# A change to a kernel

A Trainium2 kernel in raw Bass. Each change is traced through the code before it is run; then its result is given, and at the end why.

## The inputs

From the reference program:

~~~python
kernel_name = 'mk_adaln_d2_jaxref_r8_2cc54f'
~~~

The reference program's inputs, by name, type and shape:

~~~text
L0_attn_x: float32 [16, 256, 128]
L0_attn_Wq: float32 [128, 128]
L0_attn_Wv: float32 [128, 128]
L0_attn_Wc: float32 [128, 128]
L0_attn_Wp1: float32 [128, 128]
L0_attn_Wp2: float32 [128, 128]
L0_attn_identity: float32 [128]
L0_ffn_Wqkv: float32 [6, 128, 3072]
L0_ffn_q_scale: float32 [6, 64]
L0_ffn_k_scale: float32 [6, 64]
L0_ffn_Wo: float32 [6, 1024, 128]
L0_ffn_ln_g: float32 [6, 128]
L0_ffn_ln_b: float32 [6, 128]
L0_ffn_W1: float32 [6, 128, 682]
L0_ffn_b1: float32 [6, 682]
L0_ffn_W2: float32 [6, 341, 128]
L0_ffn_b2: float32 [6, 128]
L0_c: float32 [16, 128]
L0_wmod: float32 [128, 768]
L1_attn_wqkv: float32 [128, 144]
L1_attn_bqkv: float32 [144]
L1_attn_w_attn_out: float32 [128, 128]
L1_attn_b_attn_out: float32 [128]
L1_attn_w_in: float32 [128, 512]
L1_attn_conv_w: float32 [256, 4]
L1_attn_conv_b: float32 [256]
L1_attn_w_xproj: float32 [256, 40]
L1_attn_w_dt: float32 [8, 256]
L1_attn_b_dt: float32 [256]
L1_attn_A_log: float32 [256, 16]
L1_attn_Dp: float32 [256]
L1_attn_w_out: float32 [256, 128]
L1_ffn_router_w: float32 [128, 16]
L1_ffn_wg_r: float32 [16, 128, 32]
L1_ffn_wu_r: float32 [16, 128, 32]
L1_ffn_wd_r: float32 [16, 32, 128]
L1_ffn_wg_s: float32 [2, 128, 64]
L1_ffn_wu_s: float32 [2, 128, 64]
L1_ffn_wd_s: float32 [2, 64, 128]
L1_c: float32 [16, 128]
L1_wmod: float32 [128, 768]
~~~

## The kernel

This version passes the check below. Parts that the changes do not touch are left out, as marked.

~~~python
from contextlib import ExitStack
import numpy as np
import concourse.bass as bass
from concourse import mybir
ALU = mybir.AluOpType
ACT = mybir.ActivationFunctionType
AX = mybir.AxisListType
F32 = mybir.dt.float32
BF16 = mybir.dt.bfloat16
P = 128
B = 16
T = 256
# ... lines 13 to 17 left out
        self.nc, self.dram, self.out, self.ctx = nc, dram, out, ctx
    def sb(self, ctx, name, shape, dt=F32):
        return ctx.enter_context(self.nc.sbuf_tensor(name, shape, dt))
    def ps(self, ctx, name, shape, dt=F32):
        return ctx.enter_context(self.nc.psum_tensor(name, shape, dt))
def sems(nc, ctx, names):
    return [ctx.enter_context(nc.semaphore(n)) for n in names.split()]
def clear_released_semaphores(nc):
    ids = sorted(nc.released_uncleared_semaphores)
    nc.all_engine_barrier()
    first = ids[0]
    for this, after in zip(ids, ids[1:] + [None]):
        if after != this + 1:
            nc.gpsimd.sem_clear(range(first, this + 1))
            first = after
    nc.all_engine_barrier()
def setup_stage(k):
    nc, d = k.nc, k.dram
    with ExitStack() as ctx:
# ... lines 37 to 43 left out
        loaded, exped, siluing, silu_ready, mod_ready, gating, gate_ready = sems(
# ... lines 45 to 93 left out
def polar_schedule(low=1e-6):
    steps = []
# ... lines 96 to 104 left out
def polar_stage(k):
    nc, d = k.nc, k.dram
    steps = polar_schedule()
    with ExitStack() as ctx:
# ... lines 109 to 111 left out
        rows = k.sb(ctx, "polar_rows", [P, 2])
# ... lines 113 to 118 left out
        loaded, squared, rowed, summed, normed, scaled, gram, poly, next_x, next_t, stored = sems(
# ... lines 120 to 128 left out
        def _(act):
            act.wait_ge(summed, 1)
            nc.scalar.activation(norm[:, :], NN[:, :], ACT.Sqrt).then_inc(normed, 1)
            for n in range(len(steps)):
                act.wait_ge(next_x, n + 1)
                nc.scalar.activation(X[:, :, :], v(XN), ACT.Copy).then_inc(stored, 1)
        @block.vector
        def _(dve):
            nc.vector.memset(ones[:, :], 1.0).then_inc(squared, 1)
            dve.wait_ge(loaded, 64)
            nc.vector.tensor_tensor(sq[:, :, :], X[:, :, :], X[:, :, :], ALU.mult).then_inc(squared, 1)
            dve.wait_ge(squared, 2)
            nc.vector.tensor_reduce(rows[:, :], sq[:, :, :], AX.X, ALU.add).then_inc(rowed, 1)
# ... lines 142 to 147 left out
            last.then_inc(scaled, 1)
            for n, (a, b) in enumerate(steps):
# ... lines 150 to 159 left out
                nc.vector.tensor_copy(k.PT[:, :, :], v(TN)).then_inc(scaled, 1)
        @block.tensor
        def _(pe):
            pe.wait_ge(rowed, 1)
            nc.tensor.matmul(NN[:, :], ones[:, :], rows[:, :], start=True, stop=True).then_inc(summed, 1)
            for n in range(len(steps)):
                pe.wait_ge(scaled, n + 1)
                if n:
                    pe.wait_ge(stored, n)
# ... lines 169 to 178 left out
def rows_stage(k, which, pairs):
    nc = k.nc
    with ExitStack() as ctx:
        row_ps = k.ps(ctx, f"rows{which}_ps", [P, 2, 4, P])
        filled, copied = sems(nc, ctx, f"ro{which}_filled ro{which}_copied")
# ... lines 184 to 199 left out
def modulate_stage(k, which, xhat, scale_row, shift_row):
    nc = k.nc
    G = 4
    with ExitStack() as ctx:
        scaled, = sems(nc, ctx, f"mo{which}_scaled")
# ... lines 205 to 208 left out
        def _(dve):
            for i, g in enumerate(range(0, B, G)):
                nc.vector.tensor_tensor(h[:, g:g + G], h[:, g:g + G], wide(scale_row, g), ALU.mult).then_inc(scaled, 1)
                dve.wait_ge(scaled, i + 1)
                nc.vector.tensor_tensor(h[:, g:g + G], h[:, g:g + G], wide(shift_row, g), ALU.add)
def residual_stage(k, which, y, gate_row):
    nc = k.nc
    G = 4
    with ExitStack() as ctx:
        gated, = sems(nc, ctx, f"re{which}_gated")
# ... lines 219 to 232 left out
def norm_stage(k, which, xhat):
    nc = k.nc
    NG, G = 4, NT // 4
    with ExitStack() as ctx:
# ... lines 237 to 239 left out
        centred, squared, summed, meaned, rooted = sems(
# ... lines 241 to 254 left out
        def _(dve):
            for g in range(NG):
# ... lines 257 to 261 left out
                nc.vector.tensor_tensor(xhat[:, s, :], k.x[:, s, :], mean[:, s].unsqueeze(2).to_broadcast([P, G, P]),
                                        ALU.subtract).then_inc(centred, 1)
# ... lines 264 to 284 left out
def scan_stage(k, xhat, gate_row):
# ... lines 286 to 297 left out
    at = nup
# ... lines 299 to 307 left out
    with ExitStack() as ctx:
# ... lines 309 to 312 left out
        Wc = k.sb(ctx, "scan_WcT", [P, P])
# ... lines 314 to 327 left out
        (loaded, staged, turned, hT_ready, proj_ready, q_stored, v_stored, inited, z_ready, sq_ready, mean_ready,
         rinv_ready, combined, qv_ready, y_ready, gated, added, odds_moved, log_ready) = sems(
# ... lines 330 to 334 left out
        def _(sp):
            sp.dma_start(Wq[:, :], d["WqT"]).then_inc(loaded, 16)
            sp.dma_start(Wv[:, :], d["WvT"]).then_inc(loaded, 16)
            sp.dma_start(Wc[:, :], d["WcT"]).then_inc(loaded, 16)
            sp.dma_start(idn[:, :], d["L0_attn_identity"].rearrange("(p a) -> p a", a=1)).then_inc(loaded, 16)
# ... lines 340 to 346 left out
        def _(pe):
            for b in range(B):
# ... lines 349 to 355 left out
                pe.wait_ge(loaded, 64)
# ... lines 357 to 364 left out
            pe.wait_ge(inited, 3)
# ... lines 366 to 398 left out
        def _(act):
            nc.scalar.preload_act_table_set('natural_log_exp_and_others')
            for b in range(B):
# ... lines 402 to 407 left out
                nc.scalar.activation(vT[:, b, :], z_ps[:, b % 2, 0:T], ACT.Copy).then_inc(v_stored, 1)
# ... lines 409 to 418 left out
            act.wait_ge(inited, 3)
# ... lines 420 to 434 left out
        def _(dve):
            nc.vector.memset(avg[:, :], 1.0 / P).then_inc(inited, 1)
            nc.vector.memset(eps[:, :], 1e-8).then_inc(inited, 1)
            dve.wait_ge(loaded, 64)
            nc.vector.tensor_copy(E[:, 0, :], idn[:, 0:1].to_broadcast([P, B])).then_inc(inited, 1)
# ... lines 440 to 476 left out
DEPTH, HEADS, HD, WIN = 6, 16, 64, 32
INNER = HEADS * HD
FF = int(P * 4 * 2 / 3)
PAIRS = HEADS // 2
# ... lines 481 to 490 left out
    def __init__(self, nc, ctx, name, n=1):
        self.sem, self.n = ctx.enter_context(nc.semaphore(name)), n
    def at(self, u, j):
        return (u + 2) * self.n + j
# ... lines 495 to 498 left out
        self.I, self.k = I, k
# ... lines 500 to 528 left out
def fill_tables():
    count, first = 1, {}
# ... lines 531 to 539 left out
    count, last = start + here * (ROUNDS - 1), {}
# ... lines 541 to 560 left out
def transformer_stage(k, z):
    nc, d = k.nc, k.dram
    with ExitStack() as ctx:
        sb = lambda name, shape, dt=F32: k.sb(ctx, "tf_" + name, shape, dt)
# ... lines 565 to 613 left out
        ev = lambda name, n=1: Event(nc, ctx, "tf_" + name, n)
        consts, mults, zeroed, masks_ready, tabled, tables_saved, weights = sems(
            nc, ctx, "tf_consts tf_mults tf_zeroed tf_masks_ready tf_tabled tf_tables_saved tf_weights")
        filled, copied = sems(nc, ctx, "tf_filled tf_copied")
# ... lines 618 to 624 left out
        scored, maxed, centred, exped, den_sum, den_inv, prob_ready, o_copied, out_done, z_added = (
# ... lines 626 to 628 left out
        hidden, gelued, gated, y_done, y_added = ev("hidden", 3), ev("gelued", 3), ev("gated", 3), ev("y_done"), ev("y_added")
        block = ctx.enter_context(nc.Block())
        @block.sync
        def _(sp):
# ... lines 633 to 636 left out
            for l in range(DEPTH):
                sp.dma_start(mult[:, l, :, :], d["rope_scales"][l:l + 1, :, :].to_broadcast([P, 4, HD])).then_inc(mults, 16)
# ... lines 639 to 746 left out
        def _(pool):
# ... lines 748 to 760 left out
            def normalise(step, kind):
# ... lines 762 to 765 left out
                nc.gpsimd.tensor_tensor(v, v, rn[:, t, HEADS * kind:HEADS * (kind + 1)].unsqueeze(2)
                                        .to_broadcast([P, HEADS, HD]), ALU.mult).then_inc(normed.sem, 1)
# ... lines 768 to 794 left out
        def _(pe):
# ... lines 796 to 893 left out
            def output(step):
# ... lines 895 to 902 left out
                last.then_inc(out_done.sem, 1)
# ... lines 904 to 923 left out
            def narrow(step):
# ... lines 925 to 935 left out
                last.then_inc(y_done.sem, 1)
# ... lines 937 to 978 left out
        def _(act):
# ... lines 980 to 983 left out
            def copy_input(F, slot):
                act.wait_ge(filled, F + 1)
                nc.scalar.activation(xsT[:, slot, WIN:WIN + T], trans[:, 0, 0:T], ACT.Copy).then_inc(copied, 1)
# ... lines 987 to 1000 left out
            def copy_part(step, kind):
# ... lines 1002 to 1005 left out
                nc.scalar.activation(dst, src, ACT.Copy).then_inc(copied, 1)
# ... lines 1007 to 1011 left out
            def copy_probs(step):
                act.wait_ge(filled, place(step, "p") + 1)
                nc.scalar.activation(probT[:, step.t(3), :, :], flat2(trans).rearrange("p (a c) -> p a c", a=PAIRS),
                                     ACT.Copy).then_inc(copied, 1)
            def keep_out(step):
                act.wait_ge(pv_done.sem, pv_done.at(step.tile(3), 2))
                nc.scalar.activation(oT[:, step.t(3), :, :], flat2(mixed).rearrange("p (a c) -> p a c", a=PAIRS),
                                     ACT.Copy).then_inc(o_copied.sem, 1)
# ... lines 1020 to 1073 left out
        def _(dve):
# ... lines 1075 to 1127 left out
            def add_output(step):
                tau, t, unit = step.tile(4), step.t(4), step.unit(4)
                g, s = unit // 2, unit % 2 * 2 + t
                dve.wait_ge(out_done.sem, out_done.at(tau, 1))
# ... lines 1132 to 1154 left out
            def add_hidden(J, g):
                dve.wait_ge(y_done.sem, y_done.at(J, 1))
# ... lines 1157 to 1188 left out
QH, QD = 16, 8
QG, QS = 4, 4
# ... lines 1191 to 1203 left out
        self.I, self.k = I, k
# ... lines 1205 to 1218 left out
def mqa_stage(k, h):
# ... lines 1220 to 1222 left out
    with ExitStack() as ctx:
        sb = lambda name, shape, dt=F32: k.sb(ctx, "mq_" + name, shape, dt)
        Wq, Wk, Wv, Wout = sb("Wq", [P, QS, P]), sb("Wk", [P, P]), sb("Wv", [P, 32]), sb("Wout", [P, P])
# ... lines 1226 to 1246 left out
        ev = lambda name, n=1: Event(nc, ctx, "mq_" + name, n)
        loaded, inited, masked = sems(nc, ctx, "mq_loaded mq_inited mq_masked")
# ... lines 1249 to 1252 left out
        x_filled, qa_ready, ot_copied, back, inverted, o_ready, o_turned, oT_ready, y_done, y_added = (
            ev(n, TT) for n in "x_filled qa_ready ot_copied back inverted o_ready o_turned oT_ready y_done y_added".split())
        pv_done, kept, settled = ev("pv_done", 3), ev("kept", 4), ev("settled", 4)
        block = ctx.enter_context(nc.Block())
        @block.sync
        def _(sp):
            for e in hu_ready:
                e.start(sp)
            for dst, name in ((Wq[:, :, :], "mqa_Wq"), (Wk[:, :], "mqa_Wk"), (Wv[:, :], "mqa_Wv"),
                              (Wout[:, :], "L1_attn_w_attn_out"), (bq[:, :], "mqa_bq"), (bk[:, :], "mqa_bk"),
                              (bv[:, :], "mqa_bv"), (bout[:, :], "mqa_bout"), (mask32[:, :, :], "causal_mask")):
                sp.dma_start(dst, d[name]).then_inc(loaded, 16)
# ... lines 1265 to 1271 left out
        def _(pool):
            nc.gpsimd.memset(mx[:, :, :, :], 0.0).then_inc(inited, 1)
            nc.gpsimd.memset(ones[:, :], 1.0).then_inc(inited, 1)
            kept.start(pool)
            settled.start(pool)
            pool.wait_ge(loaded, 144)
            def keep(n, i, j):
# ... lines 1279 to 1283 left out
                nc.gpsimd.affine_select(heads, heads, pattern=[[0, 2 * QS], [1, P]], base=0, channel_multiplier=-1,
                                        compare_op=ALU.is_ge, fill=0.0).then_inc(kept.sem, 1)
# ... lines 1286 to 1293 left out
        def _(pe):
            for e in (f_filled, v_filled, scored, x_filled, e_filled, pv_done, back, o_turned, y_done):
                e.start(pe)
            pe.wait_ge(loaded, 144)
            pe.wait_ge(inited, 2)
            pe.wait_ge(masked, 2)
            def front(n, part):
# ... lines 1301 to 1306 left out
                else:
                    pe.wait_ge(f_copied.sem, f_copied.at(u, part))
# ... lines 1309 to 1358 left out
            def attend(n, lag, c):
# ... lines 1360 to 1362 left out
                else:
                    pe.wait_ge(kept.sem, kept.at(u, c + 2))
# ... lines 1365 to 1385 left out
            def output(n, t):
# ... lines 1387 to 1389 left out
                nc.tensor.matmul(back_ps[:, P:2 * P], ones[:, :], bout[:, :], start=False, stop=True).then_inc(y_done.sem, 1)
# ... lines 1391 to 1422 left out
        def _(act):
            for e in (f_copied, v_copied, exped, ot_copied, oT_ready):
                e.start(act)
            act.wait_ge(loaded, 144)
# ... lines 1427 to 1432 left out
            def front(n, part):
                u, p = n.unit(0), n.ring(0, 2)
                act.wait_ge(f_filled.sem, f_filled.at(u, part + 1))
# ... lines 1436 to 1451 left out
            def values(n):
# ... lines 1453 to 1456 left out
                nc.scalar.activation(V1[:, n.ring(1, 4), :, :], front_ps[:, 0:TT * 32].rearrange("p (t e) -> p t e", t=TT),
                                     ACT.Copy).then_inc(v_copied.sem, 1)
            def copy_product(n, lag, t):
# ... lines 1460 to 1462 left out
                nc.scalar.activation(OT[:, t, :], pv_ps[:, :], ACT.Copy).then_inc(ot_copied.sem, 1)
            def copy_out(n, lag, t):
                u = n.unit(lag)
                act.wait_ge(o_turned.sem, o_turned.at(u, t + 1))
                act.wait_ge(y_done.sem, y_done.at(u - 1, t + 1))
                nc.scalar.activation(oT[:, t, :], back_ps[:, 0:P], ACT.Copy).then_inc(oT_ready.sem, 1)
# ... lines 1469 to 1486 left out
        def _(dve):
            for e in (maxed, qa_ready, inverted, o_ready, y_added):
                e.start(dve)
            dve.wait_ge(loaded, 144)
            nc.vector.tensor_copy(mask[:, :, :], mask32[:, :, :]).then_inc(masked, 1)
            nc.vector.tensor_copy(identb[:, :], k.ident[:, :]).then_inc(masked, 1)
            dve.wait_ge(inited, 2)
# ... lines 1494 to 1506 left out
            def normalise(n, lag, t):
# ... lines 1508 to 1514 left out
                nc.vector.tensor_tensor(o[:, t, :, :, :], heads[:, :, :, 0:QD],
                                        dens.unsqueeze(3).to_broadcast([P, QS, QG, QD]), ALU.mult).then_inc(o_ready.sem, 1)
            def add_output(n, t):
                u = n.unit(3)
                dve.wait_ge(y_done.sem, y_done.at(u, t + 1))
# ... lines 1520 to 1530 left out
                        normalise(n, 3, 1)
                    if i == 2 and n.has(1):
                        shift(n, 1, 0)
                    if i == 3 and n.has(3):
                        add_output(n, 1)
                    if i == 4 and n.has(2):
                        normalise(n, 2, 0)
            all_turns(dve, body)
# ... lines 1539 to 1545 stand in the diff
    with ExitStack() as ctx:
        sb = lambda name, shape, dt=F32: k.sb(ctx, "mb_" + name, shape, dt)
        Win = sb("Win", [P, 2 * DI])
        taps = sb("taps", [P, DC, DI])
        Wc = sb("Wc", [P, DC, DI])
# ... lines 1551 to 1564 stand in the diff
        du = sb("du", [P, 2, NB, T])
        Csb = sb("Csb", [P, 2, PAIRS, 2, T])
        inp = sb("inp", [P, 4, 2, NB, T])
        state = sb("state", [P, 3, 2, NB, T])
        read = sb("read", [P, 3, 2, NB, T])
        yT = sb("yT", [P, 2, NB, T])
# ... lines 1571 to 1583 stand in the diff
        decayed, scanned, weighted, summed = (ev(n, PAIRS) for n in "decayed scanned weighted summed".split())
# ... lines 1585 to 1593 stand in the diff
                engine.wait_ge(event.sem, event.at(u, m + 1))
        @block.sync
        def _(sp):
            for e in stored + spread:
                e.start(sp)
# ... lines 1599 to 1618 stand in the diff
                nc.gpsimd.tensor_tensor(delta[:, v % 2, :, :], pos[:, :, :], soft[:, :, :], ALU.add)\
                    .then_inc(delta_ready.sem, 1)
# ... lines 1621 to 1626 stand in the diff
                    return
                if m == 0:
                    pool.wait_ge(spread[u % 2].sem, spread[u % 2].at(u // 2, 16))
                pool.wait_ge(scanned.sem, scanned.at(u, m + 1))
                wait_place(pool, summed, s, 3)
                nc.gpsimd.tensor_tensor(read[:, s % 3, :, :, :], state[:, s % 3, :, :, :],
# ... lines 1633 to 1661 stand in the diff
                                            xT[:, v % 2, DC - 1:DC - 1 + T], start=True, stop=True)
                last.then_inc(res_done.sem, 1)
# ... lines 1664 to 1670 stand in the diff
                pe.wait_ge(xd_ready.sem, xd_ready.at(v, 1))
                for b in range(NB):
                    last = nc.tensor.matmul(F1[:, b * T:(b + 1) * T], Wdt[:, b * P:(b + 1) * P], xd[0:DR, v % 2, :],
                                            start=True, stop=True)
                last.then_inc(dt_done.sem, 1)
            def spread_b(s):
                u, m = at_slot(s)
# ... lines 1678 to 1689 stand in the diff
                if u < 0:
                    return
                pe.wait_ge(weighted.sem, weighted.at(u, m + 1))
                if m == 0:
                    pe.wait_ge(yT_ready.sem, yT_ready.at(u - 1, 1))
                for j in range(2):
                    last = nc.tensor.matmul(y_ps[:, :], k.ident[:, :], read[:, s % 3, j, :, :],
                                            start=(m == 0 and j == 0), stop=False, skip_group_check=True)
                last.then_inc(summed.sem, 1)
                if m == PAIRS - 1:
                    for b in range(NB):
                        last = nc.tensor.matmul(y_ps[:, b * T:(b + 1) * T], D[:, b, :], uu[:, u % 3, b, :],
                                                start=False, stop=True, skip_group_check=True)
                    last.then_inc(y_done.sem, 1)
            def output(u):
                pe.wait_ge(yT_ready.sem, yT_ready.at(u, 1))
                pe.wait_ge(sres_ready.sem, sres_ready.at(min(u + 2, B - 1), 1))
                for t in range(TT):
                    for b in range(NB):
                        last = nc.tensor.matmul(F0[:, t * P:(t + 1) * P], yT[:, u % 2, b, t * P:(t + 1) * P],
# ... lines 1710 to 1737 stand in the diff
                act.wait_ge(res_done.sem, res_done.at(v - 2, 1))
                nc.scalar.activation(xT[:, v % 2, DC - 1:DC - 1 + T], F0[:, 0:T], ACT.Copy).then_inc(x_ready.sem, 1)
            def silus(v):
                act.wait_ge(conved.sem, conved.at(v, 1))
                act.wait_ge(y_done.sem, y_done.at(v - 3, 1))
                act.wait_ge(du_ready.sem, du_ready.at(v - 3, 1))
                for b in range(NB):
                    last = nc.scalar.activation(uu[:, v % 3, b, :], F1[:, b * T:(b + 1) * T], ACT.Silu,
                                                bias=conv_b[:, b:b + 1])
                last.then_inc(u_ready.sem, 1)
                act.wait_ge(res_done.sem, res_done.at(v, 1))
                act.wait_ge(yT_ready.sem, yT_ready.at(v - 3, 1))
                nc.scalar.activation(sres[:, v % 3, :, :], F0.rearrange("p (b t) -> p b t", b=NB), ACT.Silu)\
                    .then_inc(sres_ready.sem, 1)
                nc.scalar.preload_act_table_set('natural_log_exp_and_others')
            def copy_small(v):
# ... lines 1754 to 1760 stand in the diff
                for b in range(NB):
                    nc.scalar.activation(pos[:, b, :], F1[:, b * T:(b + 1) * T], ACT.Relu, bias=b_dt[:, b:b + 1])
                for b in range(NB):
                    last = nc.scalar.activation(soft[:, b, :], F1[:, b * T:(b + 1) * T], ACT.Abs, bias=b_dt[:, b:b + 1])
                last.then_inc(dt_taken.sem, 1)
                act.wait_ge(dt_taken.sem, dt_taken.at(v, 1))
                nc.scalar.activation(soft[:, :, :], soft[:, :, :], ACT.Exp, scale=-1.0).then_inc(grown.sem, 1)
            def soften(v):
                act.wait_ge(grown.sem, grown.at(v, 1))
                nc.scalar.activation(soft[:, :, :], soft[:, :, :], ACT.Ln, bias=1.0).then_inc(soft_ready.sem, 1)
            def decays(s):
# ... lines 1772 to 1774 left out
                if s == 0:
                    act.wait_ge(a_ready, 2)
                if m == 0:
                    act.wait_ge(delta_ready.sem, delta_ready.at(u, 1))
                wait_place(act, scanned, s, 2)
                for j in range(2):
                    for b in range(NB):
                        last = nc.scalar.activation(decay[:, s % 2, j, b, 1:T], delta[:, u % 2, b, 1:T], ACT.Exp,
# ... lines 1783 to 1800 stand in the diff
            for e in (inp_ready, scanned, yT_ready, out_added):
# ... lines 1802 to 1807 stand in the diff
                nc.vector.tensor_scalar(D[:, b, :], k.ident[:, :], Dp[:, b:b + 1], None, ALU.mult).then_inc(scaled, 1)
            dve.wait_ge(a_ready, 1)
            nc.vector.tensor_scalar(A[:, :, :], A[:, :, :], -1.0, None, ALU.mult).then_inc(a_ready, 1)
            def put_in(s):
                u, m = at_slot(s)
                if u < 0:
                    return
                if m == 0:
                    dve.wait_ge(du_ready.sem, du_ready.at(u, 1))
                dve.wait_ge(B_done.sem, B_done.at(u, m + 1))
                wait_place(dve, scanned, s, 4)
                nc.vector.tensor_tensor(inp[:, s % 4, :, :, :], du[:, u % 2, :, :].unsqueeze(1).to_broadcast([P, 2, NB, T]),
                                        Bps.rearrange("p (j t) -> p j t", j=2).unsqueeze(2)
                                        .to_broadcast([P, 2, NB, T]), ALU.mult).then_inc(inp_ready.sem, 1)
            def scan(s):
# ... lines 1823 to 1826 left out
                dve.wait_ge(decayed.sem, decayed.at(u, m + 1))
                wait_place(dve, weighted, s, 3)
# ... lines 1829 to 1831 left out
            def gate(u):
                dve.wait_ge(y_done.sem, y_done.at(u, 1))
                dve.wait_ge(out_done.sem, out_done.at(u - 2, 1))
                nc.vector.tensor_tensor(yT[:, u % 2, :, :], y_ps.rearrange("p (b t) -> p b t", b=NB), sres[:, u % 3, :, :],
                                        ALU.mult).then_inc(yT_ready.sem, 1)
            def add_output(u):
                dve.wait_ge(out_done.sem, out_done.at(u, 1))
                tiles = h[:, u * TT:(u + 1) * TT, :]
                nc.vector.tensor_tensor(tiles, tiles, F0[:, 0:TT * P].rearrange("p (t c) -> p t c", t=TT), ALU.add)\
                    .then_inc(out_added.sem, 1)
# ... lines 1842 to 1851 left out
def moe_stage(k, h, gate_row):
    nc, d = k.nc, k.dram
    NR = NE * MR
    with ExitStack() as ctx:
        sb = lambda name, shape, dt=F32: k.sb(ctx, "me_" + name, shape, dt)
# ... lines 1857 to 1871 left out
        one = sb("one", [P, 2, NE])
# ... lines 1873 to 1878 left out
        ev = lambda name, n=TT: Event(nc, ctx, "me_" + name, n)
        loaded, = sems(nc, ctx, "me_loaded")
# ... lines 1881 to 1889 left out
        def _(sp):
            for e in hu_ready:
                e.start(sp)
            for dst, name in ((Wg[:, :], "moe_Wg"), (Wu[:, :], "moe_Wu"), (Wsh[:, :], "moe_Wsh"),
                              (Wd[:, :, :], "moe_Wd"), (iota[:, :], "expert_numbers")):
                sp.dma_start(dst, d[name]).then_inc(loaded, 16)
# ... lines 1896 to 1902 left out
        def _(pe):
            for e in (turned, routed, up_done, hid_turned, y_done):
                e.start(pe)
            pe.wait_ge(loaded, 80)
# ... lines 1907 to 1924 left out
            def down(u, t):
                pe.wait_ge(scaled.sem, scaled.at(u, t + 1))
# ... lines 1927 to 1934 left out
                last.then_inc(y_done.sem, 1)
# ... lines 1936 to 1946 left out
        def _(act):
            for e in (hT_ready, exped, silued, hid_copied):
                e.start(act)
            def copy_turned(u, p):
                act.wait_ge(turned.sem, turned.at(u, 1))
                act.wait_ge(up_done.sem, up_done.at(u - 2, TT))
                nc.scalar.activation(hT[:, p, :], tr_ps[:, 0:T], ACT.Copy).then_inc(hT_ready.sem, 1)
# ... lines 1954 to 1961 left out
            def copy_hidden(u, t):
                act.wait_ge(hid_turned.sem, hid_turned.at(u, t + 1))
                nc.scalar.activation(hidT[:, t, 0:4, :], t_ps.rearrange("p (a c) -> p a c", a=4), ACT.Copy)
                nc.scalar.activation(hidT[:, t, 4, :], y_ps[:, P:2 * P], ACT.Copy).then_inc(hid_copied.sem, 1)
# ... lines 1966 to 1977 left out
        def _(dve):
# ... lines 1979 to 1981 left out
            dve.wait_ge(loaded, 80)
            def route(u, t):
# ... lines 1984 to 2003 left out
                nc.vector.tensor_scalar(weight[:, t, :], top[:, t, 0:2], wsum[:, t:t + 1], None, ALU.mult)\
                    .then_inc(weighted.sem, 1)
                dve.wait_ge(weighted.sem, weighted.at(u, t + 1))
# ... lines 2007 to 2013 left out
            def gate_hidden(u, t):
# ... lines 2015 to 2022 left out
                nc.vector.tensor_tensor(x, x, comb[:, t, :].unsqueeze(2).to_broadcast([P, NE, MR]), ALU.mult)\
                    .then_inc(scaled.sem, 1)
            def residual(u, t):
                dve.wait_ge(y_done.sem, y_done.at(u, t + 1))
                row = gate_row[:, u, :] if isinstance(u, int) else \
                    gate_row[:, bass.ds(u, 1), :].rearrange("p a c -> p (a c)")
                nc.vector.tensor_tensor(gy[:, t, :], y_ps[:, 0:P], row, ALU.mult).then_inc(gated.sem, 1)
# ... lines 2030 to 2039 left out
def store_stage(k):
    nc = k.nc
    with ExitStack() as ctx:
        stored, = sems(nc, ctx, "st_stored")
        block = ctx.enter_context(nc.Block())
        @block.sync
        def _(sp):
            sp.dma_start(k.out.rearrange("b (t p) d -> p (b t) d", p=P), k.x[:, :, :]).then_inc(stored, 16)
            sp.wait_ge(stored, 16)
def build(nc, dram, out):
    with ExitStack() as ctx:
# ... lines 2051 to 2079 left out
        with ExitStack() as third:
# ... lines 2081 to 2090 left out
            with ExitStack() as rows:
                gate_row = k.sb(rows, "gate_row2", [P, B, P])
# ... lines 2093 to 2095 left out
        with ExitStack() as fourth:
            y = k.sb(fourth, "y3", [P, NT, P])
            gate_row = k.sb(fourth, "gate_row3", [P, B, P])
            with ExitStack() as rows:
                scale_row = k.sb(rows, "scale_row3", [P, B, P])
                shift_row = k.sb(rows, "shift_row3", [P, B, P])
# ... lines 2102 to 2107 left out
def shape_constants():
    f = np.float32
    half = np.arange(0, HD, 2, dtype=f)
    inv_freq = f(1.0) / np.power(f(10000.0), half / f(HD))
    tok = np.arange(T, dtype=f)
    freqs = tok[:, None] * inv_freq[None, :]
    base_scale = (half + f(0.4 * HD)) / f(1.4 * HD)
    scale = np.power(base_scale[None, :], ((tok - f(T // 2)) / f(WIN // 2))[:, None])
    cos, sin = np.cos(freqs), np.sin(freqs)
    both = lambda x, y: np.concatenate([x, y], axis=1)
    inv = f(1.0) / scale
    rope = np.stack([both(cos * scale, cos * scale), both(-sin * scale, sin * scale),
                     both(cos * inv, cos * inv), both(-sin * inv, sin * inv)])
    rope = rope.reshape(4, TT, P, HD).transpose(2, 0, 1, 3).astype(f)
    i = np.arange(P)[:, None] % WIN
    j = np.arange(2 * WIN)[None, :]
    open_ = (j - WIN <= i) & (i <= j)
    first = open_ & ((np.arange(P)[:, None] >= WIN) | (j >= WIN))
    local = np.stack([np.where(first, 0, MASKED), np.where(open_, 0, MASKED)], axis=1).astype(f)
# ... lines 2127 to 2133 stand in the diff
def kernel(**inputs):
    import concourse.bacc as _bacc
    from concourse.bass_utils import run_bass_kernel_spmd as _run
    nc = _bacc.Bacc("TRN2", target_bir_lowering=False, num_devices=1)
    a = {name: np.asarray(value) for name, value in inputs.items()}
    arrays = {}
    arrays["L0_attn_x"] = a["L0_attn_x"]
    arrays["cT"] = np.stack([a["L0_c"].T, a["L1_c"].T], axis=1)
# ... lines 2142 to 2151 left out
    arrays["Wqkv_split"] = np.concatenate([qkv[:, :, :2 * INNER], v_columns], axis=2)
    arrays["W2_b2"] = np.pad(np.concatenate([a["L0_ffn_W2"], a["L0_ffn_b2"][:, None, :]], axis=1),
                             ((0, 0), (0, 3 * P - FF - 1), (0, 0)))
    sides = np.pad(a["L0_ffn_b1"].reshape(DEPTH, 2, FF), ((0, 0), (0, 0), (0, 3 * P - FF)))
    arrays["ff_b1"] = sides.reshape(DEPTH, 6, P).transpose(0, 2, 1)
    arrays["ln_gb"] = np.stack([a["L0_ffn_ln_g"].T, a["L0_ffn_ln_b"].T], axis=2)
    qs, ks = a["L0_ffn_q_scale"], a["L0_ffn_k_scale"]
    arrays["rope_scales"] = np.stack([qs, np.roll(qs, HD // 2, axis=1), ks, np.roll(ks, HD // 2, axis=1)], axis=1)
    w, bias = a["L1_attn_wqkv"], a["L1_attn_bqkv"]
    group = lambda v: np.pad(v.reshape(-1, QS, QG, QD), ((0, 0), (0, 0), (0, 0), (0, 32 - QD))).reshape(-1, QS, P)
    rows = lambda v: np.tile(np.pad(v, ((0, 0), (0, 32 - QD))), (1, QG))
    one = (np.arange(32) == QD).astype(np.float32)
    arrays.update(mqa_Wq=group(w[:, :P]), mqa_Wk=rows(w[:, P:P + QD]), mqa_Wv=np.pad(w[:, P + QD:], ((0, 0), (0, 32 - QD))),
                  mqa_bq=group(bias[None, :P])[0].T, mqa_bk=(rows(bias[None, P:P + QD])[0] + np.tile(one, QG))[:, None],
                  mqa_bv=np.pad(bias[None, P + QD:], ((0, 0), (0, 32 - QD))) + one,
                  mqa_bout=a["L1_attn_b_attn_out"][None, :], L1_attn_w_attn_out=a["L1_attn_w_attn_out"])
    blocks = lambda v: v.reshape(NB, P, -1).transpose(1, 0, 2)
# ... lines 2169 to 2175 stand in the diff
                  moe_Wsh=np.concatenate([wide(a["L1_ffn_wg_s"]), wide(a["L1_ffn_wu_s"]), a["L1_ffn_router_w"]], axis=1),
                  moe_Wd=down.reshape(HB, P, P).transpose(1, 0, 2))
    arrays.update(shape_constants())
    arrays = {"in_" + n: np.ascontiguousarray(v) for n, v in arrays.items()}
    dram = {n[3:]: nc.dram_tensor(n, v.shape, mybir.dt.from_np(v.dtype), kind="ExternalInput").ap()
            for n, v in arrays.items()}
    out = nc.dram_tensor("out_x", (B, T, P), F32, kind="ExternalOutput").ap()
    build(nc, dram, out)
    result = _run(nc, [arrays], core_ids=[0])
    return result.results[0]["out_x"]
~~~

## The check

Each version is built for the chip and then run in the instruction-level simulator with its race detector on. The run must end, and the outputs must be finite and agree with the reference within bounds. A version can fail by a data race, a semaphore race, a deadlock, NaN or inf, wrong values, a read of memory that it has not written, or a refusal by the build. The simulator fills memory that was never written with NaN and refuses most reads of bytes that still belong to an earlier tile. The race detector takes semaphore waits and drains, with what follows from them, as order. Queue order serves between TensorE's matmuls and transposes, except in the row-tile case below; on another engine it does not order a compute instruction's write after an earlier compute instruction's read, whatever the distance. It also counts as data races, when nothing orders them, two engines on one PSUM bank and 32-partition quadrant, reads included; two matmuls from different row tiles of one tiling mode into one bank and quadrant; and two Pool instructions in which different Q7 cores both read or both write the same 16 partitions, the cores being counted from each operand's start partition. A wait on an engine's compute instruction covers its earlier compute instructions. Most reads of SBUF or PSUM bytes last written under another tensor's name are refused, padding included.

## Change 1, to the kernel above

~~~diff
--- before.py
+++ after.py
@@ -1539,7 +1539,8 @@
 DI, DS, DC, DR = 2 * P, 16, 4, P // 16
 NB = DI // P
 PAIRS = DS // 2
-FRONT = PAIRS + 2
+FRONT = PAIRS + 3
+B_ROW, C_ROW, SMALL = 32, 64, 80
 def mamba_stage(k, h):
     nc, d = k.nc, k.dram
     SLOTS = range(-FRONT, B * PAIRS + 5)
@@ -1551,14 +1552,16 @@
         conv_b, b_dt, Dp = sb("conv_b", [P, NB]), sb("b_dt", [P, NB]), sb("Dp", [P, NB])
         D = sb("D", [P, NB, P])
         A = sb("A", [P, NB, DS])
-        Wx = sb("Wx", [P, NB, DR + 2 * DS])
+        Wx = sb("Wx", [P, NB, SMALL])
         Wdt = sb("Wdt", [DR, DI])
         Wout = sb("Wout", [P, NB, P])
-        sel = sb("sel", [DR + 2 * DS, DS])
+        sel32, sel = sb("sel32", [P, DS]), sb("sel", [P, DS], BF16)
         xT = sb("xT", [P, 2, DC - 1 + T])
         uu = sb("u", [P, 3, NB, T])
         sres = sb("sres", [P, 3, NB, T])
-        xd = sb("xd", [DR + 2 * DS, 2, T])
+        xd = sb("xd", [SMALL, 2, T])
+        split = sb("split", [P, 2, T], BF16)
+        left, mid = sb("left", [B_ROW + DS, T]), sb("mid", [B_ROW + DS, T], BF16)
         pos = sb("pos", [P, NB, T])
         soft = sb("soft", [P, NB, T])
         delta = sb("delta", [P, 2, NB, T])
@@ -1571,13 +1574,15 @@
         psum = k.ps(ctx, "mb_psum", [P, 8, 512])
         decay = psum[:, 0:4].rearrange("p (r j) (b t) -> p r j b t", r=2, b=NB)
         Bps, y_ps, F0, F1 = (psum[:, i] for i in range(4, 8))
-        kept = nc.dram_tensor("mb_kept", [2, 2 * DS, T], F32, kind="Internal").ap()
+        kept = nc.dram_tensor("mb_kept", [2, DS, T], F32, kind="Internal").ap()
         ev = lambda name, n=1: Event(nc, ctx, "mb_" + name, n)
-        loaded, scaled, a_ready, inited = sems(nc, ctx, "mb_loaded mb_scaled mb_a_ready mb_inited")
+        loaded, scaled, a_ready, inited, sel_ready = sems(nc, ctx, "mb_loaded mb_scaled mb_a_ready mb_inited mb_sel_ready")
         (turned, x_ready, conved, u_ready, res_done, sres_ready, small_done, xd_ready, dt_done, dt_taken, absolute, grown,
-         soft_ready, delta_ready, du_ready, y_done, yT_ready, out_done, out_added) = (ev(n) for n in (
+         soft_ready, delta_ready, du_ready, y_done, yT_ready, out_done, out_added, left_ready, mid_ready, mid_kept,
+         split_ready) = (ev(n) for n in (
              "turned x_ready conved u_ready res_done sres_ready small_done xd_ready dt_done dt_taken absolute grown "
-             "soft_ready delta_ready du_ready y_done yT_ready out_done out_added").split())
+             "soft_ready delta_ready du_ready y_done yT_ready out_done out_added left_ready mid_ready mid_kept "
+             "split_ready").split())
         stored = [ev("stored0", 16), ev("stored1", 16)]
         spread = [ev("spread0", 16), ev("spread1", 16)]
         B_done, inp_ready = ev("B_done", PAIRS), ev("inp_ready", PAIRS)
@@ -1585,9 +1590,9 @@
         block = ctx.enter_context(nc.Block())
         def at_slot(s):
             return (s // PAIRS, s % PAIRS) if 0 <= s < B * PAIRS else (-1, 0)
-        def front_at(s):
-            v, part = (s + FRONT) // PAIRS, (s + FRONT) % PAIRS
-            return (v if v < B else -1), part
+        def fronts_at(s):
+            first = (s + FRONT) // PAIRS
+            return [(v, s + FRONT - PAIRS * v) for v in (first - 1, first) if 0 <= v < B]
         def wait_place(engine, event, s, ring):
             u, m = at_slot(s - ring)
             if u >= 0:
@@ -1599,20 +1604,21 @@
             for dst, src in ((Win[:, :], d["L1_attn_w_in"]), (taps[:, :, :], d["mb_conv_rows"].to_broadcast([P, DC, DI])),
                              (conv_b[:, :], d["mb_conv_b"]), (b_dt[:, :], d["mb_b_dt"]), (Dp[:, :], d["mb_Dp"]),
                              (A[:, :, :], d["mb_A_log"]), (Wx[:, :, :], d["mb_Wx"]), (Wdt[:, :], d["L1_attn_w_dt"]),
-                             (Wout[:, :, :], d["mb_Wout"]), (sel[:, :], d["select"])):
+                             (Wout[:, :, :], d["mb_Wout"]), (sel32[:, :], d["select"])):
                 sp.dma_start(dst, src).then_inc(loaded, 16)
             for u in range(B):
                 p = u % 2
                 sp.wait_ge(xd_ready.sem, xd_ready.at(u, 1))
-                sp.dma_start(kept[p], xd[DR:DR + 2 * DS, p, :]).then_inc(stored[p].sem, 16)
+                sp.dma_start(kept[p], xd[C_ROW:C_ROW + DS, p, :]).then_inc(stored[p].sem, 16)
                 sp.wait_ge(stored[p].sem, stored[p].at(u // 2, 16))
                 sp.wait_ge(weighted.sem, weighted.at(u - 2, PAIRS))
-                sp.dma_start(Csb[:, p, :, :, :], kept[p:p + 1, DS:2 * DS, :].rearrange("o (m j) t -> o m j t", j=2)
+                sp.dma_start(Csb[:, p, :, :, :], kept[p:p + 1, :, :].rearrange("o (m j) t -> o m j t", j=2)
                              .to_broadcast([P, PAIRS, 2, T])).then_inc(spread[p].sem, 16)
         @block.gpsimd
         def _(pool):
-            for e in (delta_ready, du_ready, weighted):
+            for e in (delta_ready, du_ready, weighted, left_ready, split_ready):
                 e.start(pool)
+            nc.gpsimd.memset(split[:, :, :], 0.0).then_inc(inited, 1)
             nc.gpsimd.memset(xT[:, :, 0:DC - 1], 0.0).then_inc(inited, 1)
             def steps(v):
                 pool.wait_ge(soft_ready.sem, soft_ready.at(v, 1))
@@ -1621,6 +1627,18 @@
                 pool.wait_ge(delta_ready.sem, delta_ready.at(v, 1))
                 nc.gpsimd.tensor_tensor(du[:, v % 2, :, :], delta[:, v % 2, :, :], uu[:, v % 3, :, :], ALU.mult)\
                     .then_inc(du_ready.sem, 1)
+            def split_b(v):
+                rows = slice(B_ROW, B_ROW + DS)
+                pool.wait_ge(xd_ready.sem, xd_ready.at(v, 1))
+                nc.gpsimd.tensor_tensor(left[rows, :], xd[rows, v % 2, :], split[rows, v % 2, :], ALU.subtract)\
+                    .then_inc(left_ready.sem, 1)
+                pool.wait_ge(left_ready.sem, left_ready.at(v, 1))
+            def split_low(v):
+                rows = slice(B_ROW, B_ROW + DS)
+                pool.wait_ge(mid_ready.sem, mid_ready.at(v, 1))
+                nc.gpsimd.tensor_tensor(split[96:96 + DS, v % 2, :], left[rows, :], mid[rows, :], ALU.subtract)\
+                    .then_inc(split_ready.sem, 1)
+                pool.wait_ge(split_ready.sem, split_ready.at(v, 1))
             def weight(s):
                 u, m = at_slot(s)
                 if u < 0:
@@ -1633,29 +1651,38 @@
                                         Csb[:, u % 2, m, :, :].unsqueeze(2).to_broadcast([P, 2, NB, T]), ALU.mult)\
                     .then_inc(weighted.sem, 1)
             for s in SLOTS:
-                v, part = front_at(s)
                 weight(s - 1)
-                if part == 6 and v >= 0:
-                    steps(v)
+                for v, part in fronts_at(s):
+                    if part in (6, 7):
+                        wait_place(pool, weighted, s, 1)
+                    if part == 6:
+                        split_b(v)
+                    if part == 7:
+                        split_low(v)
+                    if part == 8:
+                        steps(v)
         @block.tensor
         def _(pe):
             for e in (turned, conved, res_done, small_done, dt_done, out_done, B_done, y_done, summed):
                 e.start(pe)
             pe.wait_ge(loaded, 160)
             pe.wait_ge(scaled, 1 + NB)
+            pe.wait_ge(sel_ready, 1)
+            pe.wait_ge(inited, 3)
             def turn(v):
                 pe.wait_ge(out_added.sem, out_added.at(v - 3, 1))
                 for t in range(TT):
                     last = nc.tensor.transpose(F0[:, t * P:(t + 1) * P], h[:, v * TT + t, :], k.ident[:, :])
                 last.then_inc(turned.sem, 1)
-            def convolve(v):
-                pe.wait_ge(x_ready.sem, x_ready.at(v, 1))
-                pe.wait_ge(dt_taken.sem, dt_taken.at(v - 1, 1))
-                for b in range(NB):
-                    for tap in range(DC):
-                        last = nc.tensor.matmul(F1[:, b * T:(b + 1) * T], Wc[:, tap, b * P:(b + 1) * P],
-                                                xT[:, v % 2, tap:tap + T], start=(tap == 0), stop=(tap == DC - 1))
-                last.then_inc(conved.sem, 1)
+            def convolve(v, b):
+                if b == 0:
+                    pe.wait_ge(x_ready.sem, x_ready.at(v, 1))
+                    pe.wait_ge(dt_taken.sem, dt_taken.at(v - 1, 1))
+                for tap in range(DC):
+                    last = nc.tensor.matmul(F1[:, b * T:(b + 1) * T], Wc[:, tap, b * P:(b + 1) * P],
+                                            xT[:, v % 2, tap:tap + T], start=(tap == 0), stop=(tap == DC - 1))
+                if b == NB - 1:
+                    last.then_inc(conved.sem, 1)
             def gate_in(v):
                 for b in range(NB):
                     last = nc.tensor.matmul(F0[:, b * T:(b + 1) * T], Win[:, DI + b * P:DI + (b + 1) * P],
@@ -1664,7 +1691,7 @@
             def narrow(v):
                 pe.wait_ge(u_ready.sem, u_ready.at(v, 1))
                 for b in range(NB):
-                    last = nc.tensor.matmul(F1[0:DR + 2 * DS, 0:T], Wx[:, b, :], uu[:, v % 3, b, :],
+                    last = nc.tensor.matmul(F1[0:SMALL, 0:T], Wx[:, b, :], uu[:, v % 3, b, :],
                                             start=(b == 0), stop=(b == NB - 1))
                 last.then_inc(small_done.sem, 1)
             def widen(v):
@@ -1678,12 +1705,13 @@
                 if u < 0:
                     return
                 if m == 0:
-                    pe.wait_ge(xd_ready.sem, xd_ready.at(u, 1))
+                    pe.wait_ge(split_ready.sem, split_ready.at(u, 1))
+                    pe.wait_ge(mid_kept.sem, mid_kept.at(u, 1))
                 pe.wait_ge(inp_ready.sem, inp_ready.at(u, m))
                 for j in range(2):
                     n = 2 * m + j
-                    last = nc.tensor.matmul(Bps[:, j * T:(j + 1) * T], sel[:, n:n + 1].to_broadcast([DR + 2 * DS, P]),
-                                            xd[:, u % 2, :], start=True, stop=True)
+                    last = nc.tensor.matmul(Bps[:, j * T:(j + 1) * T], sel[:, n:n + 1].to_broadcast([P, P]),
+                                            split[:, u % 2, :], start=True, stop=True)
                 last.then_inc(B_done.sem, 1)
             def add_states(s):
                 u, m = at_slot(s)
@@ -1710,28 +1738,29 @@
                                                 Wout[:, b, :], start=(b == 0), stop=(b == NB - 1))
                 last.then_inc(out_done.sem, 1)
             for s in SLOTS:
-                v, part = front_at(s)
                 add_states(s - 2)
                 spread_b(s + 2)
-                if v >= 0:
+                for v, part in fronts_at(s):
                     if part == 0:
                         turn(v)
-                    if part == 1:
-                        convolve(v)
+                    if part in (1, 2):
+                        convolve(v, part - 1)
+                    if part == 3:
                         gate_in(v)
-                    if part == 3:
+                    if part == 5:
                         narrow(v)
-                    if part == 4:
+                    if part == 6:
                         widen(v)
-                if s >= PAIRS and s % PAIRS == 3:
+                if s >= PAIRS and s % PAIRS == 2:
                     output(s // PAIRS - 1)
         @block.scalar
         def _(act):
-            for e in (x_ready, u_ready, sres_ready, xd_ready, dt_taken, absolute, grown, soft_ready, decayed):
+            for e in (x_ready, u_ready, sres_ready, xd_ready, dt_taken, absolute, grown, soft_ready, decayed, mid_ready,
+                      mid_kept):
                 e.start(act)
             nc.scalar.preload_act_table_set('natural_log_exp_and_others')
             act.wait_ge(loaded, 160)
-            act.wait_ge(inited, 2)
+            act.wait_ge(inited, 3)
             nc.scalar.activation(A[:, :, :], A[:, :, :], ACT.Exp).then_inc(a_ready, 1)
             def copy_x(v):
                 act.wait_ge(turned.sem, turned.at(v, 1))
@@ -1754,7 +1783,17 @@
                 act.wait_ge(small_done.sem, small_done.at(v, 1))
                 act.wait_ge(stored[v % 2].sem, stored[v % 2].at(v // 2 - 1, 16))
                 act.wait_ge(B_done.sem, B_done.at(v - 2, PAIRS))
-                nc.scalar.activation(xd[:, v % 2, :], F1[0:DR + 2 * DS, 0:T], ACT.Copy).then_inc(xd_ready.sem, 1)
+                act.wait_ge(left_ready.sem, left_ready.at(v - 2, 1))
+                rows = slice(B_ROW, B_ROW + DS)
+                nc.scalar.activation(split[rows, v % 2, :], F1[rows, 0:T], ACT.Copy)
+                nc.scalar.activation(xd[:, v % 2, :], F1[0:SMALL, 0:T], ACT.Copy).then_inc(xd_ready.sem, 1)
+            def split_mid(v):
+                rows = slice(B_ROW, B_ROW + DS)
+                act.wait_ge(left_ready.sem, left_ready.at(v, 1))
+                act.wait_ge(split_ready.sem, split_ready.at(v - 1, 1))
+                nc.scalar.activation(mid[rows, :], left[rows, :], ACT.Copy).then_inc(mid_ready.sem, 1)
+                act.wait_ge(mid_ready.sem, mid_ready.at(v, 1))
+                nc.scalar.activation(split[64:64 + DS, v % 2, :], mid[rows, :], ACT.Copy).then_inc(mid_kept.sem, 1)
             def bend(v):
                 act.wait_ge(dt_done.sem, dt_done.at(v, 1))
                 act.wait_ge(delta_ready.sem, delta_ready.at(v - 1, 1))
@@ -1783,18 +1822,18 @@
                                                     scale=A[:, b, 2 * m + j:2 * m + j + 1])
                 last.then_inc(decayed.sem, 1)
             for s in SLOTS:
-                v, part = front_at(s)
                 decays(s + 2)
-                if v >= 0:
+                for v, part in fronts_at(s):
                     if part == 0:
                         copy_x(v)
-                    if part == 2:
+                    if part == 4:
                         silus(v)
-                    if part == 3:
+                    if part == 5:
                         copy_small(v)
-                    if part == 4:
+                    if part == 6:
                         bend(v)
-                    if part == 5:
+                        split_mid(v)
+                    if part == 7:
                         soften(v)
         @block.vector
         def _(dve):
@@ -1802,6 +1841,7 @@
                 e.start(dve)
             nc.vector.memset(decay[:, :, :, :, 0:1], 0.0).then_inc(inited, 1)
             dve.wait_ge(loaded, 160)
+            nc.vector.tensor_copy(sel[:, :], sel32[:, :]).then_inc(sel_ready, 1)
             nc.vector.tensor_tensor(Wc[:, :, :], Win[:, 0:DI].unsqueeze(1).to_broadcast([P, DC, DI]), taps[:, :, :], ALU.mult)\
                 .then_inc(scaled, 1)
             for b in range(NB):
@@ -2127,7 +2167,9 @@
     even = (np.arange(P) // WIN % 2 == 0)[:, None, None]
     local = np.where(even, np.roll(local, WIN, axis=2), local)
     causal = np.where(np.arange(P)[None, :] <= np.arange(P)[:, None], 0, MASKED).astype(f)
-    select = np.eye(DR + 2 * DS, dtype=f)[:, DR:DR + DS]
+    select = np.zeros((P, DS), f)
+    for row in (32, 64, 96):
+        select[row:row + DS] = np.eye(DS, dtype=f)
     numbers = np.tile(np.arange(NE, dtype=f), (P, 1))
     return {"ident": np.eye(P, dtype=f), "rope": rope, "local_mask": local, "causal_mask": causal[:, None, :],
             "select": select, "expert_numbers": numbers}
@@ -2169,7 +2211,8 @@
     arrays.update(L1_attn_w_in=a["L1_attn_w_in"], mb_conv_rows=a["L1_attn_conv_w"].T.reshape(1, DC, DI),
                   mb_conv_b=blocks(a["L1_attn_conv_b"])[:, :, 0], mb_b_dt=blocks(a["L1_attn_b_dt"])[:, :, 0],
                   mb_Dp=blocks(a["L1_attn_Dp"])[:, :, 0], mb_A_log=blocks(a["L1_attn_A_log"]),
-                  mb_Wx=blocks(a["L1_attn_w_xproj"]), L1_attn_w_dt=a["L1_attn_w_dt"], mb_Wout=blocks(a["L1_attn_w_out"]))
+                  mb_Wx=np.concatenate([np.pad(part, ((0, 0), (0, 0), (0, rest))) for part, rest in zip(
+                      np.split(blocks(a["L1_attn_w_xproj"]), [DR, DR + DS], axis=2), (B_ROW - DR, B_ROW - DS, 0))], axis=2), L1_attn_w_dt=a["L1_attn_w_dt"], mb_Wout=blocks(a["L1_attn_w_out"]))
     wide = lambda v: v.transpose(1, 0, 2).reshape(P, -1)
     down = np.concatenate([a["L1_ffn_wd_r"].reshape(-1, P), a["L1_ffn_wd_s"].reshape(-1, P)])
     arrays.update(moe_Wg=wide(a["L1_ffn_wg_r"]), moe_Wu=wide(a["L1_ffn_wu_r"]),
~~~

### Trace

1. The diff, hunk by hunk.
- Constants: `FRONT` goes from 10 to 11 (`PAIRS` = 8); `B_ROW, C_ROW, SMALL = 32, 64, 80`; `DR` = 8, `DS` = 16.
- Buffers: `Wx` and `xd` widen to 80; new `sel32`, bf16 `sel` [128,16], bf16 `split` [128,2,256], `left` fp32 [48,256], `mid` bf16 [48,256].
- `kept` shrinks to [2,16,256]; new semaphore `sel_ready`; new events `left_ready`, `mid_ready`, `mid_kept`, `split_ready`.
- `fronts_at(s)` gives up to two units per slot, parts 0 to 7 and 8 to 15.
- SP: loads `sel32`; stores `xd[64:80]`; spreads all of `kept[p]`.
- Pool: `memset(split)` on `inited`; `split_b` (part 6), `split_low` (part 7), `steps` (part 8).
- PE: waits on `sel_ready` and `inited` 3; `convolve` cut per block; `narrow` writes `F1[0:80]`; `spread_b` reads `sel` and `split`; parts renumbered; `output` moves to `s % PAIRS == 2`.
- ACT: `inited` 3; `copy_small` also writes `split[32:48]`; new `split_mid`; parts renumbered.
- DVE: casts `sel32` into `sel`.
- Host: new `select`, padded `mb_Wx`.

2. Layout. `mb_Wx` is 8+24, 16+16, 16+0 = 80 columns: dt rows 0:8, B rows 32:48, C rows 64:80. `xd[0:DR]`, `xd[64:80]` and `rows` = 32:48 agree. `select` has an identity at rows 32, 64 and 96, so `spread_b` sums `split` rows 32+n, 64+n, 96+n: high, middle and low bf16 terms of B. All other `split` rows are zero from the memset. The count of loads stays 10, so `loaded` 160 holds. `inited` gets three increments (two Pool memsets, one DVE memset); PE and ACT wait for 3. `sel` is covered by `pe.wait_ge(sel_ready, 1)`.

3. Timing. Unit v part p runs at slot s = 8v + p − 11. For v=0: part 0 at −11, part 5 at −6, part 6 at −5, part 7 at −4, part 8 at −3. For v=15: part 8 at 117, inside `range(-FRONT, 133)`. `output(u)` runs at s = 8u+10, which is part 5 of unit u+2; it waits `sres_ready.at(u+2, 1)`, produced by `silus` at part 4, one slot earlier. `turn(u+3)` at 8u+13 waits `out_added.at(u)`. The DVE slot loop (lines 1842 to 1851) is left out, so the slot of `gate` and `add_output` cannot be read.

4. Can the new waits cycle? `spread_b(s+2)` with m=0 for unit u runs at slot 8u−2; it needs `split_ready` (slot 8u−4) and `mid_kept` (8u−5), both earlier. `decays(s+2)` with m=0 also runs at 8u−2 and needs `delta_ready` from part 8 at 8u−3. ACT at part 6 runs `bend` then `split_mid`, which waits for Pool's `split_b` in the same slot; `split_b` needs only `xd_ready` from part 5 and `weighted` of s−1, an increment from Pool's own `weight(s - 1)`. `copy_small(v)` at 8v−6 waits `B_done.at(v-2, 8)`, issued at slot 8v−11. Every wait points backwards in slots.

5. ACT write of `split[32:48]`. It precedes the `xd` copy that increments `xd_ready`; a wait covers the engine's earlier instructions, so `split_b` is ordered after it. Overwrite for v after readers of v−2: PE reads are covered by `B_done.at(v-2, PAIRS)`, Pool's read by `left_ready.at(v-2, 1)`. The `F1` read is ahead of `widen`, which waits `xd_ready`. PE's read in `spread_b` follows through `split_ready`. Closed on those four waits.

6. `left` and `mid`, single buffers. `split_b(v)` writes `left`; earlier readers are `split_low(v-1)`, closed by `pool.wait_ge(split_ready…at(v, 1))`, and ACT's `split_mid(v-1)`, which Pool waited on through `mid_ready.at(v-1)`. ACT writes `mid(v)` after `split_ready.at(v-1)` covers Pool's read. ACT's own read of `mid(v-1)` (the copy incrementing `mid_kept`) is a same-engine read before a write: it precedes `copy_small(v)`, whose `xd_ready` Pool waits for before `left_ready(v)`, which ACT waits for. The chain orders it. Only rows 32:48 of `left` and `mid` are read, and they are written first.

7. `split[64:80]` and `split[96:112]` overwrites. ACT's write for v follows its `B_done.at(v-2, 8)` wait in `copy_small`. Pool's write follows `mid_ready(v)`, issued by ACT after that same wait. Ordered.

8. Pool cores counted from each operand's start. `split_b` and `split_low` have operands starting at 32 and 96, so core 0 touches partitions 32:48 and 96:112. Full-width instructions (`weight`, `steps`, memsets) touch those partitions with cores 2 and 6. Each pair needs a wait.
- Before: `wait_place(pool, weighted, s, 1)` waits for `weight(s-1)`, covering all earlier Pool work, when s−1 ≥ 0.
- After: each function waits on its own increment.
- Unit 0: part 6 at s=−5, `at_slot(-6)` gives −1, no wait. The earlier Pool instructions are the two memsets; `xd_ready(0)` comes from ACT, which waited `inited` 3. Ordered. Part 7 follows `split_b`'s self wait.
- Unit 1: part 6 at s=3; `weight(2)` is waited, and it follows `steps(0)` at −3. Unit 15: s=115, 116, inside the slot range.
- `split_low` reads 32:48 and writes 96:112 with core 0 in both counts; `split_b` wrote 32:48 with core 0.
No unordered pair remains.

9. Operand legality. Both SBUF inputs of each Pool `tensor_tensor` start at partition 32, which meets the equal-start rule that the Trainium skill, page "VectorE: DVE Perf Modes", states for `tensor_tensor`. Outputs start at 32, 64 or 96. `split_b` mixes fp32 and bf16 inputs, and `split_low` and `split_mid` write at another start partition than they read; the Trainium skill does not say whether the build refuses either. The matmul has bf16 on both operands with fp32 output.

10. PSUM `F1` and `F0` with the new parts. `convolve(v, 0)` and `(v, 1)` each open with `start=True` on disjoint columns; block 0's group is complete before block 1 clears the bits, and the data stays. `narrow` waits `u_ready`; `convolve` waits `dt_taken(v-1)`. `F0`: `gate_in(v)` at part 3 follows `convolve(v,0)`'s `x_ready` wait; `output(v-2)` at part 5 follows `sres_ready(v)`; `turn(v+1)` waits `out_added(v-2)`. For the last units `output(14)` and `output(15)` wait `sres_ready(15)`; `output(15)` overwrites `F0` after `add_output(14)`, and `yT_ready(15)` from DVE covers it if `gate(15)` follows `add_output(14)` in the unseen loop. ACT's two `F1` reads in `copy_small` are on one engine.

11. `delta` and `du` at part 8 of v (slot 8v−3): the wait ahead of the `delta` write is in unchanged context; the slot relative to s was 8v−4 before and is now one later, after `weight` waits that reach further, so the `scanned` wait in `weight` of unit v−1 covers the readers of v−2. `uu[v % 3]` rewriting waits `du_ready.at(v-3)`.

12. Values. Three bf16 terms carry about 24 bits of B; products with 1.0 are summed in fp32. Error is near fp32 rounding. SBUF grows by roughly 2.7 KiB per partition; the total cannot be formed from the printed lines.

13. Weighing. No printed line leaves an access unordered or a wait unmet. The riskiest new access is the Pool write at partition 96 beside full-width Pool instructions, closed by `wait_place(pool, weighted, s, 1)` before and the self wait on `split_ready` after. Residual risk lies in a refusal of the Pool operands and in the unseen DVE loop. The forecast is a pass.

Verdict before the run: it passes the check (chance of passing: 66 in 100).

### Result

The version passed the check. It also gave the right result on a Trainium2 chip.

## Why change 1 passed

A near version failed with a data race:

~~~text
RaceCondition: Serialization hazard (Pool instruction with Q7 core 0 reading SBUF partitions 32-47 then Pool instruction with Q7 core 2 reading SBUF partitions 32-47): the earlier instruction is Pool instruction #1221 and engine Pool is only synchronized with Pool instructions through #1220 when the current instruction issues; two Q7 cores both reading, or both writing, the same 16 SBUF partitions at the same time can corrupt data and hang the Pool engine (seen on trn2 hardware). Make the Pool engine wait for the earlier instruction's completion before it issues the current one.
Earlier instruction:
[cut]
~~~

From that version to this one:

~~~diff
--- before.py
+++ after.py
@@ -1633,4 +1633,5 @@
                 nc.gpsimd.tensor_tensor(left[rows, :], xd[rows, v % 2, :], split[rows, v % 2, :], ALU.subtract)\
                     .then_inc(left_ready.sem, 1)
+                pool.wait_ge(left_ready.sem, left_ready.at(v, 1))
             def split_low(v):
                 rows = slice(B_ROW, B_ROW + DS)
@@ -1638,4 +1639,5 @@
                 nc.gpsimd.tensor_tensor(split[96:96 + DS, v % 2, :], left[rows, :], mid[rows, :], ALU.subtract)\
                     .then_inc(split_ready.sem, 1)
+                pool.wait_ge(split_ready.sem, split_ready.at(v, 1))
             def weight(s):
                 u, m = at_slot(s)
@@ -1652,4 +1654,6 @@
                 weight(s - 1)
                 for v, part in fronts_at(s):
+                    if part in (6, 7):
+                        wait_place(pool, weighted, s, 1)
                     if part == 6:
                         split_b(v)
~~~

The exposed place was the Pool queue. `split_b` and `split_low` read operands that start at partition 32, so by the check's count Q7 core 0 reads partitions 32-47. `weight` and `steps` start at partition 0 and read those partitions with core 2.

The deciding rule comes from the check and the message: two cores both reading, or both writing, the same 16 partitions need a completion wait. The Trainium skill, page "GPSIMD Engine Reference", agrees that consecutive Pool instructions are no barrier between cores.

The near version's pair is likely `split_low(0)` (#1221) and the `delta` add in `steps(0)`. That add waits only on `soft_ready`. ACT raises it after `split_mid` waited on `left_ready`, which covers `split_b` but not `split_low`, and that fits "through #1220". `pool.wait_ge(split_ready.sem, split_ready.at(v, 1))` closes the pair.

The self wait on `left_ready` orders the next slot's `weight` after `split_b`. `wait_place(pool, weighted, s, 1)` orders both functions after `weight(s - 1)`. Removing one wait alone: not run. The kernel before change 1 prints no Pool instruction in this stage that starts at 32. The chip run was also right.

The trace in hindsight. Step 8 decided it, naming all three waits. Step 13 picked the `split_ready` self wait for the write at 96, whereas the near version's message concerns reads of 32-47.

Step 4's "Every wait points backwards in slots" is false: `split_mid` waits on `split_b` in the same slot, 8v−5. Step 12's "roughly 2.7 KiB" recounts to 320+32+1024+1024+512 = 2912 B, 2.84 KiB.

Steps 3 and 10 rested on the left-out DVE loop. The result settles that loop's ordering. It also settles step 9's doubts: the build accepts mixed fp32 and bf16 Pool inputs and outputs at another start partition.

To carry over. When a change adds a Pool instruction whose operands start at a partition other than 0 among full-width Pool instructions, check for a completion wait against both the Pool instruction before it and the one after it, read against read included. Run the first unit by hand, where ring waits such as `wait_place` are skipped.
